# A change to a kernel

A Trainium2 kernel in raw Bass. Each change is traced through the code before it is run; then its result is given, and at the end why.

## The inputs

From the reference program:

~~~python
kernel_name = 'mk_adaln_d1_jaxref_r8_2db6c0'
_drawn_inputs = setup_inputs
def setup_inputs(seed: int=0):
    np.random.seed(seed)
    _w = jnp.asarray
    def _L0_attn_setup():
        import jax, jax.numpy as jnp
        import numpy as np
        BH = 32
        BW = 32
        key = jax.random.key(seed)
        k1, k2, k3, k4 = jax.random.split(key, 4)
        B, S, K, N = (2, 256, 512, 512)
        data = jax.random.normal(k1, (B, S, K), dtype=jnp.float32)
        weight = jax.random.normal(k2, (N, K), dtype=jnp.float32) * 0.02
        bias = jax.random.normal(k3, (N,), dtype=jnp.float32) * 0.02
        Nb, Kb = (N // BH, K // BW)
        block_on = jax.random.uniform(k4, (Nb, Kb)) < 0.3
        mask = jnp.repeat(jnp.repeat(block_on, BH, axis=0), BW, axis=1).astype(jnp.int32)
        return {'data': data, 'mask': mask, 'weight': weight, 'bias': bias}
    _L0_attn_in = _L0_attn_setup()
    def _L0_ffn_setup():
        import jax, jax.numpy as jnp
        import numpy as np
        DIM = 512
        HID = 1376
        R = 16
        SCALING = 32.0 / 16.0
        def _lora_linear(x, w, a, b):
            base = jnp.einsum('bsd,od->bso', x, w)
            low = jnp.einsum('bsr,or->bso', jnp.einsum('bsd,rd->bsr', x, a), b)
            return base + low * SCALING
        key = jax.random.key(seed)
        ks = jax.random.split(key, 10)
        s_in = 1.0 / np.sqrt(DIM)
        s_hid = 1.0 / np.sqrt(HID)
        return {'x': jax.random.normal(ks[0], (4, 256, DIM), jnp.float32), 'w1': jax.random.normal(ks[1], (HID, DIM), jnp.float32) * s_in, 'w3': jax.random.normal(ks[2], (HID, DIM), jnp.float32) * s_in, 'w2': jax.random.normal(ks[3], (DIM, HID), jnp.float32) * s_hid, 'lora_A1': jax.random.normal(ks[4], (R, DIM), jnp.float32) * s_in, 'lora_B1': jax.random.normal(ks[5], (HID, R), jnp.float32) * 0.02, 'lora_A3': jax.random.normal(ks[6], (R, DIM), jnp.float32) * s_in, 'lora_B3': jax.random.normal(ks[7], (HID, R), jnp.float32) * 0.02, 'lora_A2': jax.random.normal(ks[8], (R, HID), jnp.float32) * s_hid, 'lora_B2': jax.random.normal(ks[9], (DIM, R), jnp.float32) * 0.02}
    _L0_ffn_in = _L0_ffn_setup()
    _L0_c = _w((lambda *s: np.random.randn(*s).astype(np.float32) * 0.05)(2, 512))
    _L0_wmod = _w((lambda *s: np.random.randn(*s).astype(np.float32) * 0.05)(512, 6 * 512) * 512 ** (-0.5))
    _d = {'L0_attn_data': _L0_attn_in['data'], 'L0_attn_mask': _L0_attn_in['mask'], 'L0_attn_weight': _L0_attn_in['weight'], 'L0_attn_bias': _L0_attn_in['bias'], 'L0_ffn_w1': _L0_ffn_in['w1'], 'L0_ffn_w3': _L0_ffn_in['w3'], 'L0_ffn_w2': _L0_ffn_in['w2'], 'L0_ffn_lora_A1': _L0_ffn_in['lora_A1'], 'L0_ffn_lora_B1': _L0_ffn_in['lora_B1'], 'L0_ffn_lora_A3': _L0_ffn_in['lora_A3'], 'L0_ffn_lora_B3': _L0_ffn_in['lora_B3'], 'L0_ffn_lora_A2': _L0_ffn_in['lora_A2'], 'L0_ffn_lora_B2': _L0_ffn_in['lora_B2'], 'L0_c': _L0_c, 'L0_wmod': _L0_wmod}
    _x0 = _d['L0_attn_data']
    _d['L0_attn_data'] = jax.random.normal(jax.random.fold_in(jax.random.key(seed), 1), (2, 512, 512), dtype=_x0.dtype)
    del _x0
    return _d
def setup_inputs(seed=0):
    import zlib
    import numpy as np
    out = dict(_drawn_inputs(seed))
    spreads = {}
    factors = {'L0_attn_bias': 8.0}
    for name, (base, spread) in spreads.items():
        noise = np.random.default_rng([zlib.crc32(name.encode()), seed]).standard_normal(out[name].shape)
        drawn = base * np.exp(spread * noise) if base else spread * noise
        out[name] = jnp.asarray(drawn.astype(out[name].dtype))
    for name, factor in factors.items():
        out[name] = (out[name] * factor).astype(out[name].dtype)
    return out
~~~

## The kernel

This version passes the check below. Parts that the changes do not touch are left out, as marked.

~~~python
from contextlib import ExitStack
import numpy as np
import concourse.bass as bass
from concourse import mybir
P = 128
ALU = mybir.AluOpType
ACT = mybir.ActivationFunctionType
AX = mybir.AxisListType
F32 = mybir.dt.float32
F32R = mybir.dt.float32r
I32 = mybir.dt.int32
B, S, D, HID, R = 2, 512, 512, 1376, 16
# ... lines 13 to 16 left out
KT = D // P
T = S // P
TILES = B * T
NORMS = 2 * TILES
HT = -(-HID // P)
WIDTH = [min(P, HID - j * P) for j in range(HT)]
NB = D // BLOCK
HALF = D // 2
SLOTS = 4
WARM_MATMULS = 12
RANKS = 4 * R
QUAD = 32
SHIFT_A, SCALE_A, GATE_A, SHIFT_F, SCALE_F, GATE_F = range(6)
A2_COLS = -(-HT // 2) * P
LORA_B2, LORA_B13 = 0, 2 * D
LORA_A13 = LORA_B13 + HID
LORA_A2 = LORA_A13 + D
LORA_COLS = LORA_A2 + A2_COLS
LORA_CUTS = [(LORA_B13, LORA_B13 + 2 * P), (LORA_A13, LORA_A2 + P), (LORA_B13 + 2 * P, LORA_A13),
             (LORA_B2, LORA_B13), (LORA_A2 + P, LORA_COLS)]
LORA_A = (1, 4)
LORA_LATE = (2, 4)
def lora_start(n):
    return sum(hi - lo for i, (lo, hi) in enumerate(LORA_CUTS[0:n]) if (i in LORA_LATE) == (n in LORA_LATE))
LORA_RAW = lora_start(3) + 2 * D
# ... lines 42 to 49 stand in the diff
NORM_A, NORM_F = (0, 2), (1, 3)
X1_POOL = (0, 1)
# ... lines 52 to 54 left out
def piece_mid(s):
    return (1, 2) if s == 2 else None
def piece_late(s):
    return (0, 2) if s == 1 else (s, 2) if 2 <= s < HT else None
def pieces_up(s):
    return [(s + 1, 0), (s + 1, 1)] if s + 1 < HT else []
PIECES = [(0, 0), (0, 1)]
for step in range(HT):
    PIECES += pieces_up(step) + [p for p in (piece_mid(step), piece_late(step)) if p]
PIECE = {p: r for r, p in enumerate(PIECES)}
GATE_SLOT = PIECE[HT - 1, 0] % SLOTS
GATED_SLOTS = (PIECE[HT - 1, 1] % SLOTS, PIECE[HT - 2, 2] % SLOTS)
# ... lines 67 to 77 left out
SIDE = {job: n for n, job in enumerate(SIDE_JOBS)}
def build(nc, x, x_cols, mask, weight, bias, ffn, lora, c, wmod_ca, wmod_sa, wmod, identity, consts, out):
# ... lines 80 to 82 left out
    with ExitStack() as ctx:
        def sb(name, shape, dt=F32, at=ctx):
            return at.enter_context(nc.sbuf_tensor(name, shape, dt))
        def sem(name):
            return ctx.enter_context(nc.semaphore(name))
        xt = sb("xt", [P, B, T, D])
        ht_hi = [sb(f"ht_hi{b}", [P, KT, S], F32R) for b in range(B)]
        ht_lo = [sb(f"ht_lo{b}", [P, KT, S], F32R) for b in range(B)]
        work = sb("work", [P, T, D])
        raw = sb("raw", [P, SLOTS, D])
        g = sb("g", [P, S])
        g_hi = [sb(f"g_hi{n}", [P, S], F32R) for n in range(2)]
        g_lo = [sb(f"g_lo{n}", [P, S], F32R) for n in range(2)]
# ... lines 96 to 102 stand in the diff
        total = sb("total", [P, T])
        moments = sb("moments", [P, 4, T, 2])
# ... lines 105 to 115 stand in the diff
        weight_tiles(range(1), ctx)
        with ExitStack() as early:
            wa_hi, wa_lo = [None] * B, [None] * B
            for b in (1, 0):
                wa_hi[b] = sb(f"wa_hi{b}", [P, KT, D], F32R, early)
                wa_lo[b] = sb(f"wa_lo{b}", [P, KT, D], F32R, early)
            ca_sb = sb("ca_sb", [P, KT, KT, P], at=early)
            sa_sb = sb("sa_sb", [P, KT, D], at=early)
            uv_parts = sb("uv_parts", [P, D], F32R, early)
            norm_rows = sb("norm_rows", [P, S], F32R, early)
            wmod_sb = sb("wmod_sb", [P, KT, 4 * D], at=early)
            wa = sb("wa", [P, KT, D], at=early)
            mask_sb = sb("mask_sb", [P, KT, D], I32, at=early)
            mask_part = sb("mask_part", [P, KT * NB], at=early)
            block_on = sb("block_on", [P, KT * NB], at=early)
            ct = sb("ct", [P, KT + 1, B + 1], at=early)
            silu_c = sb("silu_c", [P, KT, QUAD], at=early)
            uv_cols = sb("uv_cols", [P, KT, QUAD], at=early)
            norm_cols = sb("norm_cols", [P, T * (P + QUAD)], F32R, early)
# ... lines 135 to 140 stand in the diff
            ident = sb("ident", [P, P], at=early)
        weight_tiles(range(1, HT), ctx)
        gate_row_b = raw[:, GATE_SLOT]
# ... lines 144 to 150 stand in the diff
        up_a = ctx.enter_context(nc.psum_tensor("up_a", [P, S], F32))
        up_b = ctx.enter_context(nc.psum_tensor("up_b", [P, S], F32))
        side = [ctx.enter_context(nc.psum_tensor(f"side{n}", [P, 512], F32)) for n in range(2)]
# ... lines 154 to 160 left out
        x_loaded = [[sem(f"x_loaded{b}_{t}") for t in range(T)] for b in range(B)]
        xc_loaded = [[sem(f"xc_loaded{b}_{k}") for k in range(KT)] for b in range(B)]
# ... lines 163 to 169 left out
        lora_loaded = [sem(f"lora_loaded{n}") for n in range(len(LORA_CUTS))]
        raw_loaded = [sem(f"raw_loaded{n}") for n in range(SLOTS)]
        warm_ready = sem("warm_ready")
        silu_c_cleared = sem("silu_c_cleared")
        silu_c_ready = sem("silu_c_ready")
# ... lines 175 to 181 stand in the diff
        mask_out = sem("mask_out")
        block_on_ready = sem("block_on_ready")
# ... lines 184 to 217 left out
        gate_high_ready = sem("gate_high_ready")
        gate_parts_ready = sem("gate_parts_ready")
        gate_spread = sem("gate_spread")
# ... lines 221 to 237 left out
        low_by_dve = sem("low_by_dve")
        attn_out = sem("attn_out")
# ... lines 240 to 246 stand in the diff
        w_ready = sem("w_ready")
        down_summed = sem("down_summed")
# ... lines 249 to 262 left out
        def f32(ap):
            return ap.bitcast(F32)
# ... lines 265 to 271 left out
        def x_chunk(b, k):
            return (work, raw)[b][:, k]
        def scale_col(b, k):
            return uv_cols[:, k, 2 * b:2 * b + 1]
# ... lines 276 to 284 stand in the diff
        def gated_at(s):
            i = s - HT
            return {1: (1, 2)}.get(i, (i + 1,) if 2 <= i < HT - 1 else ())
        def lora_place(n):
            start, (lo, hi) = lora_start(n), LORA_CUTS[n]
# ... lines 290 to 293 left out
        def merge_bank(r):
            return (up_a, up_b)[r] if r < FIRST_MERGES else side[SIDE[("merge", r)] % 2]
# ... lines 296 to 308 left out
        def load_gates(queue, n, b):
            dst = (gate_row, gate_row_b)[b] if n else gate_row_a[b]
# ... lines 311 to 317 left out
        def _(sp):
# ... lines 319 to 352 left out
            for r in range(3 * HT):
# ... lines 354 to 361 left out
                if r >= SLOTS:
                    sp.wait_ge(w_ready, r - SLOTS + 1)
                else:
                    sp.wait_ge(x_low_ready[1], r + 1)
                sp.dma_start(raw[:, r % SLOTS], ffn[r]).then_inc(raw_loaded[r % SLOTS], 16)
            for b in range(B):
                sp.wait_ge(gates_ready, 2)
                if b:
                    sp.wait_ge(w_ready, PIECE[HT - 1, 0] + 1)
# ... lines 371 to 376 left out
        def _(pool):
# ... lines 378 to 399 left out
            def x_low(k):
                pool.wait_ge(x_high_ready[1], k + 1)
                nc.gpsimd.tensor_tensor(ht_lo[1][:, k], x_chunk(1, k), f32(ht_hi[1][:, k]), ALU.subtract
                                        ).then_inc(x_low_ready[1], 1)
            def low(t):
                pool.wait_ge(high_ready, KT + t + 1)
                src = work[:, t].rearrange("p (k s) -> p k s", k=KT)
# ... lines 407 to 424 stand in the diff
                nc.gpsimd.tensor_tensor(xt[:, 0, t], mid[t], xt[:, 0, t], ALU.add).then_inc(x1_by_pool, 1)
            def add_x2(n):
# ... lines 427 to 431 left out
            x_low(1)
            root(NORM_A[0], slice(0, T))
# ... lines 434 to 460 stand in the diff
                    add_x2(n)
        @block.scalar
        def _(act):
# ... lines 464 to 471 left out
            def ca_evacuate(k):
# ... lines 473 to 475 left out
                nc.scalar.activation(mod_rows[:, 0:P], up_b[:, 0:P], ACT.Copy).then_inc(ca_rows_ready, 1)
            def sa_evacuate():
                act.wait_ge(sa_out, 1)
                act.wait_ge(ca_cols_out, KT)
                nc.scalar.activation(mod_rows[:, 0:P], up_b[:, 0:P], ACT.Copy).then_inc(sa_rows_ready, 1)
            def mod_evacuate():
                act.wait_ge(mod_out, 1)
                act.wait_ge(gates_ready, 1)
                nc.scalar.activation(mod_rows[:], up_b[:, 0:HALF], ACT.Copy).then_inc(mod_rows_ready, 1)
            def x_high(b, k):
                act.wait_ge(xc_loaded[b][k], 16)
                nc.scalar.activation(ht_hi[b][:, k], x_chunk(b, k), ACT.Copy).then_inc(x_high_ready[b], 1)
# ... lines 488 to 498 left out
            def means():
                i = NORM_A[1]
                act.wait_ge(summed, T)
                nc.scalar.activation(total[:], total[:], ACT.Copy, scale=-1.0 / D).then_inc(summed, 1)
                act.wait_ge(summed, T + 1)
                nc.scalar.activation(moments[:, i, :, 0], total[:], ACT.Copy, scale=-1.0).then_inc(moments_ready[i], 1)
# ... lines 505 to 525 left out
            def norm_rows_evacuate(b):
# ... lines 527 to 529 left out
                nc.scalar.activation(norm_rows[0:TILE_ROWS], moments_bank(b)[0:TILE_ROWS], ACT.Copy
                                     ).then_inc(norm_rows_ready, 1)
            def uv_high():
                act.wait_ge(uv_selected, 1)
                nc.scalar.activation(uv_parts[:], up_a[:], ACT.Copy).then_inc(uv_high_ready, 1)
            def gate_abs(n):
                act.wait_ge(gate_out, n + 1)
                act.wait_ge(*((cols_out, 1) if n else (sa_cols_out, 1)))
                nc.scalar.activation(mod_rows[:, 0:P], gate_bank(n)[:, 0:P], ACT.Abs, scale=2.0
# ... lines 539 to 545 stand in the diff
                act.wait_ge(attn_out, T)
                nc.scalar.activation(ht_hi[0][:, q], turn_bank(q)[:], ACT.Identity, bias=shift[:, q, 0:1],
                                     scale=one_plus[:, q, 0:1]).then_inc(high_ready, 1)
# ... lines 549 to 553 left out
            def modulate_tile(t):
                act.wait_ge(turned, KT + t + 1)
                act.wait_ge(cols_ready, 1)
                src = side[SIDE[("turn", t)] % 2]
                for k in range(KT):
                    last = nc.scalar.activation(
                        work[:, t, k * P:(k + 1) * P], src[:, k * P:(k + 1) * P], ACT.Identity,
                        bias=shift[:, k, 1:2], scale=one_plus[:, k, 1:2])
                last.then_inc(h_by_act, 1)
                act.wait_ge(*h_done(KT + t))
                act.wait_ge(attn_out, TILES)
                nc.scalar.activation(ht_hi[1][:, :, t * P:(t + 1) * P], work[:, t].rearrange("p (k s) -> p k s", k=KT),
                                     ACT.Copy).then_inc(high_ready, 1)
# ... lines 567 to 570 left out
            def weight_high(r):
                act.wait_ge(merged, r + 1)
                src, dst, _ = weight_parts(r)
                nc.scalar.activation(dst, src, ACT.Copy).then_inc(w_high_ready, 1)
            def gated_high(j):
                act.wait_ge(down_scaled, j + 1)
                nc.scalar.activation(down_hi[j][0:WIDTH[j]], gated(j), ACT.Copy).then_inc(gated_high_ready, 1)
            def lora_high(n):
                lo, hi = LORA_CUTS[n]
                act.wait_ge(lora_loaded[n], 16)
                nc.scalar.activation(parts[:, lo:hi], lora_place(n), ACT.Copy).then_inc(parts_high_ready, 1)
            ca_evacuate(0)
            act.dma_start(const[:], consts).then_inc(const_loaded, 16)
# ... lines 584 to 603 left out
            act.wait_ge(gate_spread, 1)
            nc.scalar.activation(gate_row_a[0], up_b[:], ACT.Copy).then_inc(gate_copied, 1)
# ... lines 606 to 623 left out
            for s in range(B * HT):
# ... lines 625 to 638 left out
                nc.scalar.activation(g_hi[s % 2][0:w], g[0:w], ACT.Copy).then_inc(g_high_ready, 1)
# ... lines 640 to 650 left out
        def _(dve):
# ... lines 652 to 657 left out
            def moment(i, n, src):
                if n >= 2:
                    dve.wait_ge(moments_ready[i], n - 1)
                nc.vector.bn_stats(stats[:, i, n % 2], src).then_inc(stats_ready[i], 1)
# ... lines 662 to 666 left out
            def norm(b, n, t):
                i = NORM_F[b]
                dve.wait_ge(rstd_ready[i], n + 1)
                nc.vector.tensor_scalar(work[:, t], xt[:, b, t], moments[:, i, n, 0:1], rstd[:, i, n:n + 1],
                                        ALU.subtract, ALU.mult).then_inc(normed, 1)
            def centres():
                dve.wait_ge(rstd_ready[NORM_F[0]], 2)
                nc.vector.scalar_tensor_tensor(centre[:], moments[:, NORM_F[0], 0:2, 0], -1.0, rstd[:, NORM_F[0], 0:2],
                                               ALU.mult, ALU.mult).then_inc(centre_ready, 2)
            def norm_parts(b):
# ... lines 677 to 680 left out
                if b:
                    nc.vector.tensor_scalar(variance, variance, 1.0 / D, None, ALU.mult).then_inc(sums_scaled, 1)
# ... lines 683 to 697 left out
            def whole(q):
                dve.wait_ge(high_ready, q + 1)
                nc.vector.tensor_scalar(hbuf[:, q % 2], turn_bank(q)[:], one_plus[:, q, 0:1], shift[:, q, 0:1],
                                        ALU.mult, ALU.add).then_inc(h_by_dve, 1)
# ... lines 702 to 705 left out
            def x_first():
                dve.wait_ge(xc_loaded[0][0], 16)
                nc.vector.tensor_copy(ht_hi[0][:, 0], x_chunk(0, 0)).then_inc(x_first_ready, 1)
# ... lines 709 to 718 left out
            def columns_f():
                dve.wait_ge(cols_out, 1)
                src = up_b[:, 0:HALF].rearrange("p (c v h b) -> p v h c b", c=2, v=2, h=2)
# ... lines 722 to 729 left out
            def mask_weight(k):
# ... lines 731 to 737 left out
                nc.vector.tensor_tensor(tile, tile, block_on[:, blocks].unsqueeze(2).broadcast_to([P, NB, BLOCK]),
                                        ALU.mult).then_inc(wa_masked, 1)
            def masked_weight_low(b, k):
                dve.wait_ge(wa_high_ready[b], k + 1)
                nc.vector.scalar_tensor_tensor(wa_lo[b][:, k], wa[:, k], scale_col(b, k), f32(wa_hi[b][:, k]),
                                               ALU.mult, ALU.subtract).then_inc(wa_low_ready[b], 1)
# ... lines 744 to 747 left out
            def uv_split():
                dve.wait_ge(uv_high_ready, 1)
                dve.wait_ge(const_loaded, 16)
                nc.vector.scalar_tensor_tensor(uv_parts[:], f32(uv_parts[:]), const[:, KEEP_UV:KEEP_UV + 1],
                                               up_a[:], ALU.mult, ALU.add).then_inc(uv_ready, 1)
            def gates_of(n):
                dst = (gates_a, gates_f)[n]
                dve.wait_ge(gate_abs_ready, n + 1)
                nc.vector.tensor_scalar(dst[:], gate_bank(n)[:, 0:P], 0.0, -0.5, ALU.is_ge, ALU.add
                                        ).then_inc(gate_sign_ready, 1)
                dve.wait_ge(gate_sign_ready, n + 1)
                nc.vector.scalar_tensor_tensor(dst[:], mod_rows[:, 0:P], 2 * GATE_MIN, dst[:], ALU.max, ALU.mult
# ... lines 760 to 766 stand in the diff
                keep = KEEP_A if n in LORA_A else KEEP_B
                dve.wait_ge(parts_high_ready, n + 1)
                dve.wait_ge(const_loaded, 16)
                nc.vector.scalar_tensor_tensor(parts[:, lo:hi], f32(parts[:, lo:hi]), const[:, keep:keep + 1],
                                               lora_place(n), ALU.mult, ALU.add).then_inc(parts_ready, 1)
            def attn_gate(b, i):
# ... lines 773 to 780 left out
                nc.vector.scalar_tensor_tensor(mid[b * T + t], attn[b][t][:], rstd[:, NORM_A[b], t:t + 1], gate_row_a[b],
                                               ALU.mult, ALU.mult).then_inc(attn_gated, 1)
# ... lines 783 to 786 left out
            def merge(r):
                src, _, _ = weight_parts(r)
                j, n = PIECES[r]
                rows = WIDTH[j] if n == 2 else P
                cols = D if n == 2 else KT * WIDTH[j]
                dve.wait_ge(raw_loaded[r % SLOTS], 16 * (r // SLOTS + 1))
                dve.wait_ge(merge_out, r + 1)
                w = raw[0:rows, r % SLOTS, 0:cols]
                nc.vector.scalar_tensor_tensor(w, merge_bank(r)[0:rows, 0:cols], SCALING, w,
                                               ALU.mult, ALU.add).then_inc(merged, 1)
            def weight_low(r):
                src, high, low_part = weight_parts(r)
                dve.wait_ge(w_high_ready, r + 1)
                nc.vector.tensor_tensor(low_part, src, f32(high), ALU.subtract).then_inc(w_ready, 1)
            def gate_weights(j):
# ... lines 802 to 807 left out
                nc.vector.tensor_tensor(gated(j), gated(j), gate_row_b[0:w], ALU.mult).then_inc(down_scaled, 1)
# ... lines 809 to 813 left out
            def down_end(n):
# ... lines 815 to 820 left out
                nc.vector.tensor_tensor(work[:, t], acc[t][:], gate_row[:], ALU.mult).then_inc(down_gated, 1)
# ... lines 822 to 843 left out
            moment_a(0, 2)
            moment_a(0, 3)
# ... lines 846 to 853 stand in the diff
            gate_split()
            masked_weight_low(1, 3)
# ... lines 856 to 885 left out
            for s in range(B * HT):
# ... lines 887 to 904 left out
                nc.vector.tensor_tensor(g[0:w], up_b[0:w], g[0:w], ALU.mult).then_inc(g_ready, 1)
# ... lines 906 to 937 left out
        def _(pe):
            def free_side(job):
                n = SIDE[job]
                if n < 2:
                    pe.wait_ge(*h_done(2 + n))
                else:
                    kind, index = SIDE_JOBS[n - 2]
                    if kind == "gate":
                        pe.wait_ge(gates_ready, 2)
                    elif kind == "turn":
                        pe.wait_ge(*h_done(KT + index))
                    else:
                        pe.wait_ge(merged, index + 1)
                return side[n % 2]
            def turn(q):
# ... lines 953 to 958 left out
                dst = turn_bank(q)
                for t in range(T):
                    last = nc.tensor.transpose(dst[:, t * P:(t + 1) * P], work[:, t, q * P:(q + 1) * P], ident[:])
                last.then_inc(turned, 1)
            def turn_tile(t):
                dst = free_side(("turn", t))
                pe.wait_ge(normed, 2 + t + 1)
                for k in range(KT):
                    last = nc.tensor.transpose(dst[:, k * P:(k + 1) * P], work[:, t, k * P:(k + 1) * P], ident[:])
                last.then_inc(turned, 1)
            def rows_ca(k):
# ... lines 970 to 972 left out
                for i in range(KT):
                    last = nc.tensor.matmul(up_b[i * QUAD:(i + 1) * QUAD, 0:P], silu_c[:, i], ca_sb[:, k, i],
                                            start=True, stop=True)
                last.then_inc(ca_out, 1)
# ... lines 977 to 982 left out
            def rows_sa():
                pe.wait_ge(sa_loaded, 16)
                pe.wait_ge(ca_rows_ready, KT)
                for k in range(KT):
                    for q in range(KT):
                        last = nc.tensor.matmul(up_b[q * QUAD:(q + 1) * QUAD, 0:P], silu_c[:, k],
                                                sa_sb[:, k, q * P:(q + 1) * P], start=(k == 0), stop=(k == KT - 1))
                last.then_inc(sa_out, 1)
# ... lines 991 to 994 left out
            def uv():
# ... lines 996 to 998 left out
                for k in range(KT):
                    last = nc.tensor.matmul(up_a[k * QUAD:(k + 1) * QUAD], uv_cols[:, k], wa[:, k],
                                            start=True, stop=True)
                last.then_inc(uv_out, 1)
# ... lines 1003 to 1007 left out
            def turn_moments(b):
# ... lines 1009 to 1012 left out
                dst = moments_bank(b)
                for t in range(T):
                    last = nc.tensor.transpose(dst[0:TILE_ROWS, t * P:(t + 1) * P],
                                               f32(norm_cols[:, t * P:t * P + TILE_ROWS]), ident[:])
                last.then_inc(norm_rows_out, 1)
            def mod_rows_f():
                pe.wait_ge(wmod_f_loaded, 16)
                pe.wait_ge(gate_copied, 1)
                for k in range(KT):
                    for q in range(4):
                        at = ((SHIFT_F, SCALE_F)[q // 2] - GATE_A) * D + q % 2 * HALF
                        last = nc.tensor.matmul(up_b[q * QUAD:(q + 1) * QUAD, 0:HALF], silu_c[:, k],
                                                wmod_sb[:, k, at:at + HALF], start=(k == 0), stop=(k == KT - 1))
                last.then_inc(mod_out, 1)
            def columns_f():
                pe.wait_ge(mod_rows_ready, 1)
                for c in range(2):
                    last = nc.tensor.transpose(up_b[:, c * P:(c + 1) * P], mod_rows[:, c * P:(c + 1) * P], ident[:])
                last.then_inc(cols_out, 1)
            def gate_rows(n):
                at = ((GATE_F if n else GATE_A) - GATE_A) * D
                dst = free_side(("gate", 1)) if n else up_b
# ... lines 1035 to 1039 left out
                for k in range(KT):
                    for q in range(KT):
                        last = nc.tensor.matmul(dst[q * QUAD:(q + 1) * QUAD, 0:P], silu_c[:, k],
                                                wmod_sb[:, k, at + q * P:at + (q + 1) * P],
                                                start=(k == 0), stop=(k == KT - 1))
# ... lines 1045 to 1056 stand in the diff
                pe.wait_ge(mask_summed, k + 1)
                if k:
# ... lines 1059 to 1061 left out
            def attend(b, k, m, tiles):
# ... lines 1063 to 1065 left out
                elif m == 1:
# ... lines 1067 to 1069 left out
                h, w = ((ht_hi, wa_hi), (ht_hi, wa_lo), (ht_lo, wa_hi))[m]
# ... lines 1071 to 1075 left out
            def attend_end(b):
                pe.wait_ge(norm_rows_ready, b + 1)
                pe.wait_ge(uv_ready, 1)
                for t in ORDER:
# ... lines 1080 to 1117 stand in the diff
                w = WIDTH[j]
# ... lines 1119 to 1125 stand in the diff
                up_high(s, n, dst)
                up_rest(s, n, dst, signal)
            def down(s, t):
                b, j = divmod(s, HT)
                w = WIDTH[j]
                pe.wait_ge(g_low_ready, s + 1)
                pe.wait_ge(*((gated_ready, j + 1) if b else (w_ready, PIECE[j, 2] + 1)))
# ... lines 1133 to 1137 left out
                last = nc.tensor.matmul(acc[t][:], lo, down_hi[j][0:w], start=False, stop=(j == HT - 1))
                if j == HT - 1:
                    last.then_inc(down_out, 1)
            def warm(count):
                for _ in range(count):
# ... lines 1143 to 1187 left out
            mod_rows_f()
            for m in range(1, 3):
# ... lines 1190 to 1201 stand in the diff
                turn(q)
            attend(1, 3, 2, last_two)
            attend_end(1)
            for s in range(B * HT):
# ... lines 1206 to 1209 left out
                if s:
                    up(s, 0, up_a, h1_out)
                else:
                    up_high(0, 0, up_a)
# ... lines 1214 to 1225 stand in the diff
                else:
                    up_rest(0, 1, up_b, h3_out)
# ... lines 1228 to 1239 stand in the diff
                down(B * HT - 1, t)
def launch_inputs(x, mask, weight, bias, w1, w3, w2, a1, b1, a3, b3, a2, b2, c, wmod):
    def by_feature(m):
# ... lines 1243 to 1249 stand in the diff
    def stack(rows):
        return np.tile(rows, (RANKS // R, 1))
    lora = np.zeros((P, LORA_COLS), np.float32)
    for n, (a, b) in enumerate(((a1, b1), (a3, b3))):
        rows = slice(n * RANKS, (n + 1) * RANKS)
        lora[rows, LORA_B13:LORA_B13 + HID] = stack(b.T)
        lora[rows, LORA_A13:LORA_A13 + D] = stack(a)
        lora[rows, LORA_B2 + n * D:LORA_B2 + (n + 1) * D] = stack(b2.T)
    for j, w in enumerate(WIDTH):
        at = LORA_A2 + (j // 2) * P
        lora[(j % 2) * RANKS:(j % 2 + 1) * RANKS, at:at + w] = stack(a2[:, j * P:j * P + w])
    p = np.arange(P)
# ... lines 1262 to 1269 stand in the diff
    for t in range(T):
        for r in range(ALL_ROWS):
            b, row = r // ROWS, t * QUAD + r
            consts[row, KEEP_UV] = -float(r % 3 == 1)
            for q in range(KT):
                consts[q * QUAD + 2 * b + r % ROWS // 3, UV_SELECT + row] = 1.0 if r % ROWS // 3 else -1.0
    select = np.zeros((P, 1, B + 1), np.float32)
    for q in range(KT):
        for b in range(B):
            select[q * QUAD + b, 0, b] = 1.0
    return {
        "x": x.reshape(B * S, D),
        "x_cols": x.reshape(B, P, T, KT, P).transpose(0, 4, 3, 2, 1).reshape(B, P, KT, S),
        "mask": by_feature(mask.T),
        "weight": by_feature(weight.T),
# ... lines 1285 to 1311 left out
~~~

## The check

Each version is built for the chip and then run in the instruction-level simulator with its race detector on. The run must end, and the outputs must be finite and agree with the reference within bounds. A version can fail by a data race, a semaphore race, a deadlock, NaN or inf, wrong values, a read of memory that it has not written, or a refusal by the build. The simulator fills memory that was never written with NaN and refuses most reads of bytes that still belong to an earlier tile.

## Change 1, to the kernel above

~~~diff
--- before.py
+++ after.py
@@ -42,8 +42,8 @@
 ROWS = 6
 SELECT, UV_SELECT = 0, KT
 KEEP_B = UV_SELECT + P
-KEEP_A, KEEP_UV, KEEP_GATE, HALF_ON = KEEP_B + 1, KEEP_B + 2, KEEP_B + 3, KEEP_B + 4
-CONST_COLS = HALF_ON + 2
+KEEP_A, KEEP_UV, KEEP_GATE = KEEP_B + 1, KEEP_B + 2, KEEP_B + 3
+CONST_COLS = KEEP_GATE + 1
 ALL_ROWS = B * ROWS
 TILE_ROWS = (T - 1) * QUAD + ALL_ROWS
 ORDER = (2, 3, 0, 1)
@@ -96,7 +96,6 @@
         gate_row = sb("gate_row", [P, D])
         gates_f = sb("gates_f", [P, P])
         parts = sb("parts", [P, LORA_COLS], F32R)
-        b13 = sb("b13", [P, 2, P], F32R)
         shift = sb("shift", [P, KT, B])
         one_plus = sb("one_plus", [P, KT, B])
         stats = sb("stats", [P, 4, 2, 6])
@@ -105,11 +104,10 @@
         rstd = sb("rstd", [P, 4, T])
         exponent = sb("exponent", [P, T])
         centre = sb("centre", [P, 2])
-        half_on = sb("half_on", [P, 2])
         def weight_tiles(js, at):
             for j in js:
-                up_hi.append(sb(f"w13_hi{j}", [P, KT, 2, WIDTH[j]], F32R, at))
-                up_lo.append(sb(f"w13_lo{j}", [P, KT, 2, WIDTH[j]], F32R, at))
+                up_hi.append(sb(f"w13_hi{j}", [P, 2, KT, WIDTH[j]], F32R, at))
+                up_lo.append(sb(f"w13_lo{j}", [P, 2, KT, WIDTH[j]], F32R, at))
                 down_hi.append(sb(f"w2_hi{j}", [P, D], F32R, at))
                 down_lo.append(sb(f"w2_lo{j}", [P, D], F32R, at))
         up_hi, up_lo, down_hi, down_lo = [], [], [], []
@@ -135,6 +133,7 @@
             mod_rows = sb("mod_rows", [P, HALF], at=early)
             block_ones = sb("block_ones", [P, P], at=early)
             hbuf = sb("hbuf", [P, 2, S], at=early)
+            gate_parts = sb("gate_parts", [P, P], F32R, early)
             select = sb("select", [P, KT], F32R, early)
             const = sb("const", [P, CONST_COLS], at=early)
             lora_raw = sb("lora_raw", [P, LORA_RAW], at=early)
@@ -144,7 +143,6 @@
         bias_sb = gate_row
         uv_rows = g
         gates_a = block_ones
-        gate_parts = b13[:, 0]
         mid = [wa[:, t] for t in range(T)] * B
         gate_row_a = [mask_sb[:, b].bitcast(F32) for b in range(B)]
         acc = [ctx.enter_context(nc.psum_tensor(f"acc{t}", [P, D], F32)) for t in range(T)]
@@ -175,7 +173,7 @@
         bias_cleared = sem("bias_cleared")
         uv_cols_cleared = sem("uv_cols_cleared")
         norm_cols_cleared = sem("norm_cols_cleared")
-        half_on_ready = sem("half_on_ready")
+        select_ready = sem("select_ready")
         parts_high_ready = sem("parts_high_ready")
         parts_ready = sem("parts_ready")
         mask_summed = sem("mask_summed")
@@ -240,7 +238,6 @@
         attn_gated = sem("attn_gated")
         x1_by_pool = sem("x1_by_pool")
         x1_by_dve = sem("x1_by_dve")
-        b13_ready = sem("b13_ready")
         merge_out = sem("merge_out")
         merged = sem("merged")
         w_high_ready = sem("w_high_ready")
@@ -276,9 +273,8 @@
         def weight_parts(r):
             j, n = PIECES[r]
             if n < 2:
-                half = slice(n * KT // 2, (n + 1) * KT // 2)
-                src = raw[:, r % SLOTS, 0:KT * WIDTH[j]].rearrange("p (k m n) -> p k m n", k=KT // 2, m=2)
-                return src, up_hi[j][:, half], up_lo[j][:, half]
+                src = raw[:, r % SLOTS, 0:KT * WIDTH[j]].rearrange("p (k n) -> p k n", k=KT)
+                return src, up_hi[j][:, n], up_lo[j][:, n]
             return raw[0:WIDTH[j], r % SLOTS], down_hi[j][0:WIDTH[j]], down_lo[j][0:WIDTH[j]]
         def gated(j):
             return raw[0:WIDTH[j], GATED_SLOTS[j % 2]]
@@ -407,18 +403,6 @@
                 tile = (slice(None), slice(None), slice(t * P, (t + 1) * P))
                 nc.gpsimd.tensor_tensor(ht_lo[1][tile], src, f32(ht_hi[1][tile]), ALU.subtract
                                         ).then_inc(low_by_pool, 1)
-            def spread(j):
-                w = WIDTH[j]
-                pool.wait_ge(parts_ready, 1 if j < 2 else 3)
-                pool.wait_ge(half_on_ready, 1)
-                if j == 0:
-                    pool.wait_ge(gate_spread, 1)
-                else:
-                    pool.wait_ge(merge_out, PIECE[j - 1, 1] + 1)
-                for n in range(2):
-                    nc.gpsimd.tensor_scalar(b13[:, n, 0:w],
-                                            f32(parts[:, LORA_B13 + j * P:LORA_B13 + j * P + w]),
-                                            half_on[:, n:n + 1], None, ALU.mult).then_inc(b13_ready, 1)
             def add_x1(i):
                 pool.wait_ge(attn_gated, i + 1)
                 t = ORDER[i]
@@ -434,27 +418,16 @@
             pool.wait_ge(gates_ready, 1)
             x_low(2)
             x_low(3)
-            spread(0)
             for i in X1_POOL:
                 add_x1(i)
             root(NORM_A[1], slice(0, T))
             root(NORM_F[0], slice(0, 2))
             root(NORM_F[0], slice(2, T))
-            spread(1)
-            spread(2)
-            spread(3)
-            spread(4)
-            spread(5)
             root(NORM_F[1], slice(0, 2))
-            spread(6)
             root(NORM_F[1], slice(2, T))
-            spread(7)
             low(0)
-            spread(8)
             low(1)
-            spread(9)
             low(2)
-            spread(10)
             low(3)
             for n in range(TILES):
                 if n in X2_POOL:
@@ -539,7 +512,7 @@
                                      ).then_inc(gate_abs_ready, 1)
             def gate_high():
                 act.wait_ge(gates_ready, 1)
-                nc.scalar.activation(gate_parts, gates_a[:], ACT.Copy).then_inc(gate_high_ready, 1)
+                nc.scalar.activation(gate_parts[:], gates_a[:], ACT.Copy).then_inc(gate_high_ready, 1)
             def high(q):
                 act.wait_ge(turned, q + 1)
                 act.wait_ge(cols_ready, 1)
@@ -760,7 +733,7 @@
                                                ).then_inc(gates_ready, 1)
             def gate_split():
                 dve.wait_ge(gate_high_ready, 1)
-                nc.vector.scalar_tensor_tensor(gate_parts, f32(gate_parts), const[:, KEEP_GATE:KEEP_GATE + 1],
+                nc.vector.scalar_tensor_tensor(gate_parts[:], f32(gate_parts[:]), const[:, KEEP_GATE:KEEP_GATE + 1],
                                                gates_a[:], ALU.mult, ALU.add).then_inc(gate_parts_ready, 1)
             def lora_part(n):
                 lo, hi = LORA_CUTS[n]
@@ -846,8 +819,7 @@
             columns_sa()
             masked_weight_low(1, 2)
             dve.wait_ge(const_loaded, 16)
-            nc.vector.tensor_copy(select[:], const[:, SELECT:SELECT + KT])
-            nc.vector.tensor_copy(half_on[:], const[:, HALF_ON:HALF_ON + 2]).then_inc(half_on_ready, 1)
+            nc.vector.tensor_copy(select[:], const[:, SELECT:SELECT + KT]).then_inc(select_ready, 1)
             norm_parts(0)
             uv_sum()
             gates_of(0)
@@ -1045,12 +1017,12 @@
                 last.then_inc(gate_out, 1)
             def spread_gate():
                 pe.wait_ge(gate_parts_ready, 1)
-                pe.wait_ge(half_on_ready, 1)
+                pe.wait_ge(select_ready, 1)
                 pe.wait_ge(norm_rows_ready, 1)
                 for q in range(KT):
                     last = nc.tensor.matmul(up_b[:, q * P:(q + 1) * P],
                                             select[:, q:q + 1].broadcast_to([P, P]),
-                                            gate_parts, start=True, stop=True)
+                                            gate_parts[:], start=True, stop=True)
                 last.then_inc(gate_spread, 1)
             def mask_blocks(k):
                 blocks = slice(k * NB, (k + 1) * NB)
@@ -1080,38 +1052,43 @@
                     rows = slice(t * QUAD, t * QUAD + ALL_ROWS)
                     nc.tensor.matmul(attn[b][t][:], norm_rows[rows, t * P:(t + 1) * P], uv_parts[rows],
                                      start=False, stop=True).then_inc(attn_out, 1)
-            def merge(r):
-                j, n = PIECES[r]
+            def merge_up(j):
                 w = WIDTH[j]
-                if r == 0:
+                if j == 0:
                     pe.wait_ge(uv_ready, 1)
-                elif r == 1:
                     pe.wait_ge(cols_ready, 1)
                 else:
-                    free_side(("merge", r))
-                dst = merge_bank(r)
-                if n < 2:
-                    pe.wait_ge(b13_ready, 2 * (j + 1))
-                    for k in range(KT // 2):
-                        at = LORA_A13 + (n * KT // 2 + k) * P
-                        last = nc.tensor.matmul(dst[:, k * 2 * w:(k + 1) * 2 * w], parts[:, at:at + P],
-                                                b13[:, :, 0:w], start=True, stop=True)
-                else:
-                    pe.wait_ge(parts_ready, 4 if j < 2 else len(LORA_CUTS))
-                    at, b2 = LORA_A2 + (j // 2) * P, LORA_B2 + j % 2 * D
-                    last = nc.tensor.matmul(dst[0:w], parts[:, at:at + w], parts[:, b2:b2 + D], start=True, stop=True)
-                last.then_inc(merge_out, 1)
+                    for n in range(2):
+                        free_side(("merge", PIECE[j, n]))
+                pe.wait_ge(parts_ready, 2 if j < 2 else 3)
+                b = LORA_B13 + j * P
+                for k in range(KT):
+                    at = LORA_A13 + k * P
+                    for n in range(2):
+                        rows = slice(n * RANKS, (n + 1) * RANKS)
+                        last = nc.tensor.matmul(merge_bank(PIECE[j, n])[:, k * w:(k + 1) * w], parts[rows, at:at + P],
+                                                parts[rows, b:b + w], start=True, stop=True)
+                        if k == KT - 1:
+                            last.then_inc(merge_out, 1)
+            def merge_down(r):
+                j, _ = PIECES[r]
+                w = WIDTH[j]
+                free_side(("merge", r))
+                pe.wait_ge(parts_ready, 4 if j < 2 else len(LORA_CUTS))
+                at, b2 = LORA_A2 + (j // 2) * P, LORA_B2 + j % 2 * D
+                nc.tensor.matmul(merge_bank(r)[0:w], parts[:, at:at + w], parts[:, b2:b2 + D], start=True, stop=True
+                                 ).then_inc(merge_out, 1)
             def up_high(s, n, dst):
                 b, j = divmod(s, HT)
                 w = WIDTH[j]
-                pe.wait_ge(w_high_ready, PIECE[j, 1] + 1)
+                pe.wait_ge(w_high_ready, PIECE[j, n] + 1)
                 for m, w_part in enumerate((up_hi, up_lo)):
                     if m == 1:
-                        pe.wait_ge(w_ready, PIECE[j, 1] + 1)
+                        pe.wait_ge(w_ready, PIECE[j, n] + 1)
                     for k in range(KT):
                         if s == 0 and m == 0:
                             pe.wait_ge(high_ready, k + 1)
-                        nc.tensor.matmul(dst[0:w], w_part[j][:, k, n], ht_hi[b][:, k],
+                        nc.tensor.matmul(dst[0:w], w_part[j][:, n, k], ht_hi[b][:, k],
                                          start=(m == 0 and k == 0), stop=False)
             def up_rest(s, n, dst, signal):
                 b, j = divmod(s, HT)
@@ -1119,7 +1096,7 @@
                 for k in range(KT):
                     if s == 0:
                         pe.wait_ge(low_by_dve, k + 1)
-                    last = nc.tensor.matmul(dst[0:w], up_hi[j][:, k, n], ht_lo[b][:, k],
+                    last = nc.tensor.matmul(dst[0:w], up_hi[j][:, n, k], ht_lo[b][:, k],
                                             start=False, stop=(k == KT - 1))
                 last.then_inc(signal, 1)
             def up(s, n, dst, signal):
@@ -1190,12 +1167,10 @@
                 attend(1, 1, m, last_two)
             attend(1, 2, 0, last_two)
             columns_f()
-            pe.wait_ge(parts_ready, 2)
-            merge(0)
             for m in range(1, 3):
                 attend(1, 2, m, last_two)
             attend(1, 3, 0, last_two)
-            merge(1)
+            merge_up(0)
             attend(1, 3, 1, last_two)
             turn_moments(1)
             for q in range(KT):
@@ -1214,12 +1189,12 @@
                     pe.wait_ge(*h_done(1))
                     up_high(0, 1, up_b)
                     up_rest(0, 0, up_a, h1_out)
-                for at in pieces_up(s):
-                    merge(PIECE[at])
+                if pieces_up(s):
+                    merge_up(s + 1)
                 if s == 2:
                     for t in range(T):
                         down(0, t)
-                    merge(PIECE[piece_mid(s)])
+                    merge_down(PIECE[piece_mid(s)])
                 if s:
                     pe.wait_ge(g_ready, s)
                     up(s, 1, up_b, h3_out)
@@ -1228,12 +1203,12 @@
                 if s == 0:
                     gate_rows(1)
                 elif s == 1:
-                    merge(PIECE[piece_late(s)])
+                    merge_down(PIECE[piece_late(s)])
                 else:
                     for t in range(T):
                         down(s - 1, t)
                         if t == 1 and piece_late(s):
-                            merge(PIECE[piece_late(s)])
+                            merge_down(PIECE[piece_late(s)])
                 if s in STEP_TURN:
                     turn_tile(STEP_TURN[s])
             for t in range(T):
@@ -1243,7 +1218,7 @@
         return m.reshape(KT, P, -1).transpose(1, 0, 2)
     ffn = np.zeros((3 * HT, P, D), np.float32)
     for j, w in enumerate(WIDTH):
-        both = np.stack([by_feature(up[j * P:j * P + w].T) for up in (w1, w3)], axis=2)
+        both = np.stack([by_feature(up[j * P:j * P + w].T) for up in (w1, w3)], axis=1)
         for n in range(2):
             ffn[PIECE[j, n], :, 0:KT * w] = both.reshape(P, 2, KT * w)[:, n]
         ffn[PIECE[j, 2], 0:w] = w2[:, j * P:j * P + w].T
@@ -1262,8 +1237,6 @@
     consts = np.zeros((P, CONST_COLS), np.float32)
     consts[:, KEEP_B] = -(p // (2 * R) % 2)
     consts[:, KEEP_A] = -(p // R % 2)
-    for n in range(2):
-        consts[:, HALF_ON + n] = p // RANKS == n
     for q in range(KT):
         consts[[q * QUAD, q * QUAD + B], SELECT + q] = 1.0
         consts[q * QUAD + B, KEEP_GATE] = -1.0
~~~

### Trace

1. The diff, in order.
- Constants: `HALF_ON` goes; `CONST_COLS` becomes `KEEP_GATE + 1`, which is 136.
- SBUF: `b13` and `half_on` go. `gate_parts` becomes an early tile `[P, P]` F32R between `hbuf` and `select`. `up_hi`/`up_lo` become `[P, 2, KT, w]`.
- Semaphores: `half_on_ready` becomes `select_ready`; `b13_ready` goes.
- `weight_parts`: piece n now covers matrix n for all k.
- Pool: `spread` and its eleven calls go.
- ACT, DVE and PE use `gate_parts[:]`; the `half_on` copy goes.
- PE: `merge` splits into `merge_up(j)` and `merge_down(r)`; `up_high` and `up_rest` change indices, `up_high` also its waits; the call sites move.
- Host: `both` is stacked on axis 1; the `HALF_ON` columns go.

2. Host layout. `by_feature(...)` gives [128, 4, w]. Stacking on axis 1 gives [128, 2, 4, w], and `reshape(P, 2, KT * w)[:, n]` is matrix n in (k, column) order. `weight_parts` reads it as `"p (k n) -> p k n"`, [128, 4, w], and writes `up_hi[j][:, n]`, also [128, 4, w]. The readers use `[:, n, k]`. For j = 0, w = 128, 512 columns; for j = 10, w = 96, 384 columns. The indexing agrees throughout.

3. Does `merge_up` compute the same product? Host rows 0:64 hold `a1`/`b1` stacked four times, and 64:128 hold `a3`/`b3`. The former `half_on` column zeroed the other half; now `rows = slice(n * RANKS, (n + 1) * RANKS)` contracts 64 rows alone. Output column block `k * w` matches `raw` order, and DVE `merge` reads `cols = KT * WIDTH[j]`. At w = 128 the last block ends at 512 fp32, one full bank. Values agree.

4. Row tiles. n = 0 starts at partition 0 and n = 1 at 64, alternating. The Trainium skill's PSUM page says different row tiles may not write one bank × quadrant together. For j = 0 the banks are `up_a` and `up_b`. For later j, `side[SIDE[("merge", r)] % 2]`: the list is partly left out, but `pieces_up` emits (j,0) and (j,1) back to back, and `free_side` hands out banks by alternating job number, so adjacent jobs fall in different banks. All k blocks of one bank come from one row tile. `start=True` clears bits only, and nothing here accumulates. Operands start at 0 or 64, both permitted positions.

5. Count of `merge_out`. On k = 3 the n = 0 matmul increments, then n = 1. For j = 0 this gives 1, 2; for j = 1, 3, 4. Pieces run (0,0), (0,1), (1,0), (1,1), (2,0), (2,1), (0,2), (3,0), (3,1), (1,2), (2,2). At s = 1 `merge_up(2)` gives 5, 6 and `merge_down` of (0,2) gives 7. At s = 2: 8, 9, then 10 for (1,2), 11 for (2,2). At s = 9, `merge_up(10)` precedes piece (9,2), and s = 10 ends with (10,2), making 33. The DVE wait `merge_out, r + 1` matches, since the TensorE page states matmuls complete in program order.

6. Is `up_a` overwritten before DVE reads it? `up_high(0, 0, up_a)` now waits `w_high_ready` at 1 rather than 2. ACT's `weight_high(0)` waits `merged` at 1, so DVE has read `up_a`. `up_high(0, 1, up_b)` waits 2, hence `merged` at 2. For middle s = 5, n = 0 waits PIECE[5,0] + 1, covering exactly the half it reads; `m == 1` waits `w_ready` likewise. Could the looser wait have guarded `up_a` against the previous step's readers? At s = 11 and above that wait is long satisfied, so it cannot have been that guard; the guard is in left-out lines.

7. Are operands of `merge_up` ready? `parts_ready` at 2 means cuts 0 and 1: B13 columns for j < 2, and all of A13. For j ≥ 2 the wait is 3, adding B13 from 2P. That equals the thresholds of the removed `spread` plus the removed wait of 2.

8. Waits that went with Pool's `spread`: `parts_ready`, `half_on_ready`, `gate_spread`, `merge_out`. The last two protected `b13` only. `add_x1` has `attn_gated`; `low` has `high_ready` at KT + t + 1, and ACT raises that after `attn_out, TILES`. The `root` bodies are left out, but roots already ran back to back before.

9. `gate_parts`: ACT writes it before `gate_high_ready`, DVE rewrites it before `gate_parts_ready`, PE waits on that. `select` has its own increment, and PE waits `select_ready` at 1. The early area is later weight memory. Approximate early offsets: `hbuf` ends near 112188, `gate_parts` 112700, `const` 113260, `lora_raw` 120940, `ident` 121452. `w13_hi10` begins at 110592 and covers `gate_parts`. Its writer, ACT, waits `merged` after `merge_out` increments that follow `spread_gate` on PE, so the old reads are finished. `ident` moves past the weights' end at 120832. Persistent space falls by 1032 bytes while early grows by about 500.

10. Could the moved waits form a cycle? `merge_up(0)` waits `cols_ready` before either product, where r = 0 did not need it. DVE's order of `columns_f` and `merge(0)` is left out; PE raises `cols_out` earlier than `merge(0)` in both versions, so nothing printed makes DVE merge first. The attends it now follows need `masked_weight_low(1, 3)`, printed ahead of the DVE span that is left out. Similarly both `free_side` waits now precede the n = 0 matmuls. For merges r and r + 1, the second waits on the job before r, already issued on PE: an earlier merge, gate or turn. No printed line makes that job depend on r.

11. Weighing: no certain fault appears. The riskiest new access is `up_high(0, 0, up_a)` over the merge bank, closed by `act.wait_ge(merged, r + 1)` in `weight_high`. The residual risk is a cycle through the left-out DVE or ACT order. The forecast is a pass.

Verdict before the run: it passes the check (chance of passing: 77 in 100).

### Result

The version passed the check.

## Why change 1 passed

A near version failed with a data race:

~~~text
PsumBankConflict: PSUM bank conflict (core 0): PE WRITE(up_a) and the earlier PE WRITE(up_a) both use PSUM bank 4, partitions 0-31, and nothing orders them: the earlier instruction is PE instruction #196 and engine PE is only synchronized with PE instructions through #187. PSUM collision: two Tensor Engine matmuls from different row tiles (stationary operands at SBUF partitions 0 and 64, tiling mode 64x128) write the same PSUM bank quadrant (partitions 0-127 and 0-127) without ordering. The PE array runs different row tiles of one tiling mode concurrently; on trn2 this is NRT error 1004 (PSUM_COLLISION) at 4 or more fp32 columns per matmul and silently wrong sums at 1-2 columns.
[cut]
~~~

From that version to this one (the hunks that bear on the fault; 5 others are left out):

~~~diff
--- before.py
+++ after.py
@@ -274,7 +274,6 @@
             j, n = PIECES[r]
             if n < 2:
-                half = slice(n * KT // 2, (n + 1) * KT // 2)
-                src = raw[:, r % SLOTS, 0:KT * WIDTH[j]].rearrange("p (k m n) -> p k m n", k=KT // 2, m=2)
-                return src, up_hi[j][:, half], up_lo[j][:, half]
+                src = raw[:, r % SLOTS, 0:KT * WIDTH[j]].rearrange("p (k n) -> p k n", k=KT)
+                return src, up_hi[j][:, n], up_lo[j][:, n]
             return raw[0:WIDTH[j], r % SLOTS], down_hi[j][0:WIDTH[j]], down_lo[j][0:WIDTH[j]]
         def gated(j):
@@ -1054,38 +1053,41 @@
                     nc.tensor.matmul(attn[b][t][:], norm_rows[rows, t * P:(t + 1) * P], uv_parts[rows],
                                      start=False, stop=True).then_inc(attn_out, 1)
-            def merge(r):
-                j, n = PIECES[r]
+            def merge_up(j):
                 w = WIDTH[j]
-                if r == 0:
+                if j == 0:
                     pe.wait_ge(uv_ready, 1)
-                elif r == 1:
                     pe.wait_ge(cols_ready, 1)
                 else:
-                    free_side(("merge", r))
-                dst = merge_bank(r)
-                if n < 2:
-                    pe.wait_ge(parts_ready, 2 if j < 2 else 3)
-                    for k in range(KT // 2):
-                        at, b = LORA_A13 + (n * KT // 2 + k) * P, LORA_B13 + j * P
-                        for h in range(2):
-                            rows = slice(h * RANKS, (h + 1) * RANKS)
-                            last = nc.tensor.matmul(dst[:, (2 * k + h) * w:(2 * k + h + 1) * w], parts[rows, at:at + P],
-                                                    parts[rows, b:b + w], start=True, stop=True)
-                else:
-                    pe.wait_ge(parts_ready, 4 if j < 2 else len(LORA_CUTS))
-                    at, b2 = LORA_A2 + (j // 2) * P, LORA_B2 + j % 2 * D
-                    last = nc.tensor.matmul(dst[0:w], parts[:, at:at + w], parts[:, b2:b2 + D], start=True, stop=True)
-                last.then_inc(merge_out, 1)
+                    for n in range(2):
+                        free_side(("merge", PIECE[j, n]))
+                pe.wait_ge(parts_ready, 2 if j < 2 else 3)
+                b = LORA_B13 + j * P
+                for k in range(KT):
+                    at = LORA_A13 + k * P
+                    for n in range(2):
+                        rows = slice(n * RANKS, (n + 1) * RANKS)
+                        last = nc.tensor.matmul(merge_bank(PIECE[j, n])[:, k * w:(k + 1) * w], parts[rows, at:at + P],
+                                                parts[rows, b:b + w], start=True, stop=True)
+                        if k == KT - 1:
+                            last.then_inc(merge_out, 1)
+            def merge_down(r):
+                j, _ = PIECES[r]
+                w = WIDTH[j]
+                free_side(("merge", r))
+                pe.wait_ge(parts_ready, 4 if j < 2 else len(LORA_CUTS))
+                at, b2 = LORA_A2 + (j // 2) * P, LORA_B2 + j % 2 * D
+                nc.tensor.matmul(merge_bank(r)[0:w], parts[:, at:at + w], parts[:, b2:b2 + D], start=True, stop=True
+                                 ).then_inc(merge_out, 1)
             def up_high(s, n, dst):
                 b, j = divmod(s, HT)
                 w = WIDTH[j]
-                pe.wait_ge(w_high_ready, PIECE[j, 1] + 1)
+                pe.wait_ge(w_high_ready, PIECE[j, n] + 1)
                 for m, w_part in enumerate((up_hi, up_lo)):
                     if m == 1:
-                        pe.wait_ge(w_ready, PIECE[j, 1] + 1)
+                        pe.wait_ge(w_ready, PIECE[j, n] + 1)
                     for k in range(KT):
                         if s == 0 and m == 0:
                             pe.wait_ge(high_ready, k + 1)
-                        nc.tensor.matmul(dst[0:w], w_part[j][:, k, n], ht_hi[b][:, k],
+                        nc.tensor.matmul(dst[0:w], w_part[j][:, n, k], ht_hi[b][:, k],
                                          start=(m == 0 and k == 0), stop=False)
             def up_rest(s, n, dst, signal):
@@ -1219,5 +1219,5 @@
     ffn = np.zeros((3 * HT, P, D), np.float32)
     for j, w in enumerate(WIDTH):
-        both = np.stack([by_feature(up[j * P:j * P + w].T) for up in (w1, w3)], axis=2)
+        both = np.stack([by_feature(up[j * P:j * P + w].T) for up in (w1, w3)], axis=1)
         for n in range(2):
             ffn[PIECE[j, n], :, 0:KT * w] = both.reshape(P, 2, KT * w)[:, n]
~~~

The risk is in `merge_up`: contracting 64 ranks at a time turns each product into a 64-row tile, at SBUF partition 0 or 64. The PSUM page and the message give the rule: two matmuls from different row tiles of one tiling mode may not write one bank and quadrant unordered, and PE issue order does not order them.

The near version broke it. Its `for h in range(2)` picks `rows = slice(h * RANKS, (h + 1) * RANKS)`, yet both values of `h` write the same `dst`, at adjacent column blocks `(2 * k + h) * w`. The message reports writes of `up_a`, bank 4, with stationary operands at partitions 0 and 64: likely two of these matmuls in `merge(0)`. Disjoint columns do not help, because the conflict is per bank and quadrant.

Here the same `n` selects `rows` and the destination `merge_bank(PIECE[j, n])`. Within one call each bank therefore gets one row tile for all four `k`. That requires a piece to hold one matrix for all `k`, hence `"p (k n) -> p k n"`, `up_hi[j][:, n]` and `axis=1` on the host.

Reuse is guarded separately: `up_high(0, 0, up_a)` waits on `w_high_ready`, which follows `act.wait_ge(merged, r + 1)`; later `side` banks pass through `free_side`. The chip itself is not run.

The trace in hindsight. Step 4 decided it, by tying row tile and bank to `n`. Its alternation of `side` banks rested partly on the left-out `SIDE_JOBS`; the pass supports it.

Step 8, "roots already ran back to back before": true only of `root(NORM_A[1], ...)` and the two `root(NORM_F[0], ...)` calls. The two `root(NORM_F[1], ...)` calls had `spread` calls before and between them.

Step 10, "need `masked_weight_low(1, 3)`": the attends newly ahead of `merge_up(0)` are (1,2,1), (1,2,2) and (1,3,0); of `wa_lo` they read only k = 2, while the first printed read of k = 3 is in `attend(1, 3, 1)`, after it.

Steps 6 and 10 left the `up_a` guard and the DVE order open. The run ended without a race or deadlock, which settles both for the simulator.

To carry over. When a matmul's contraction is split into row tiles of one tiling mode at different SBUF start partitions, check that the tiles write different PSUM banks or quadrants or are ordered by a wait or an explicit drain; disjoint columns of one bank and quadrant are not enough.
